# Semaphore accounting for the weight and bias loads in the first block of the front phase

A Trainium2 kernel in raw Bass, reviewed for correctness before it was run.

## The reference

~~~python
import numpy as np
import jax
import jax.numpy as jnp
def _softmax(x, axis=-1):
    return jax.nn.softmax(x, axis=axis)
def _gelu(x):
    return jax.nn.gelu(x, approximate=True)
def _silu(x):
    return jax.nn.silu(x)
def _sigmoid(x):
    return jax.nn.sigmoid(x)
def _layernorm(x, axis=-1, eps=1e-05):
    m = jnp.mean(x, axis=axis, keepdims=True)
    v = jnp.var(x, axis=axis, keepdims=True)
    return (x - m) / jnp.sqrt(v + eps)
def _scatter_add(tgt, idx, src, axis=0):
    return tgt.at[idx].add(src)
def _segment_sum(src, seg, n):
    return jax.ops.segment_sum(src, seg, n)
kernel_name = 'mk_gps_d1_gnn_r8_ed7cc2'
def setup_inputs(seed: int=0):
    np.random.seed(seed)
    _w = jnp.asarray
    def _rec_inputs():
        import jax
        import jax.numpy as jnp
        _gk = jax.random.key(seed)
        x = -0.0003713 + 1 * jax.random.normal(jax.random.fold_in(_gk, 1), (6250, 256), jnp.float32)
        _s = jax.random.randint(jax.random.fold_in(_gk, 2), (50000,), 0, 6250, jnp.int32)
        _d = jax.random.randint(jax.random.fold_in(_gk, 3), (50000,), 0, 6250, jnp.int32)
        _loop = jnp.arange(6250, dtype=jnp.int32)
        src = jnp.concatenate([_s, _d, _loop])
        dst = jnp.concatenate([_d, _s, _loop])
        _o = jnp.argsort(dst, stable=True)
        src = src[_o]
        dst = dst[_o]
        return (x, src, dst)
    x, src, dst = _rec_inputs()
    def _L0_gnn_setup():
        import jax, jax.numpy as jnp
        import numpy as np
        N_NODES = 6250
        N_EDGES = 100000
        F_IN = 256
        F_HID = 128
        F_EMB = 64
        K = 2
        T = 3
        def arma_conv(x, edge_src, edge_dst, init_w, w, root_w, b, num_layers=T):
            n = x.shape[0]
            deg = jax.ops.segment_sum(jnp.ones_like(edge_src, dtype=x.dtype), edge_dst, num_segments=n)
            dinv = jnp.where(deg > 0, deg ** (-0.5), 0.0)
            norm = dinv[edge_src] * dinv[edge_dst]
            root = jnp.einsum('nf,kfg->nkg', x, root_w)
            out = None
            for t in range(num_layers):
                if t == 0:
                    h = jnp.einsum('nf,kfg->nkg', x, init_w)
                else:
                    h = jnp.einsum('nkf,kfg->nkg', out, w)
                msg = h[edge_src] * norm[:, None, None]
                h = jax.ops.segment_sum(msg, edge_dst, num_segments=n)
                h = h + root + b[None]
                out = jax.nn.relu(h)
            return out.mean(axis=1)
        key = jax.random.key(seed)
        ks = jax.random.split(key, 16)
        s = 0.05
        x = jax.random.normal(ks[0], (N_NODES, F_IN), dtype=jnp.float32)
        edge_index = jax.random.randint(ks[1], (2, N_EDGES), 0, N_NODES, dtype=jnp.int64)
        return {'x': x, 'edge_index': edge_index, 'init_w1': jax.random.normal(ks[2], (K, F_IN, F_HID), jnp.float32) * s, 'w1': jax.random.normal(ks[3], (K, F_HID, F_HID), jnp.float32) * s, 'root_w1': jax.random.normal(ks[4], (K, F_IN, F_HID), jnp.float32) * s, 'b1': jnp.zeros((K, F_HID), jnp.float32), 'init_w2': jax.random.normal(ks[5], (K, F_HID, F_EMB), jnp.float32) * s, 'w2': jax.random.normal(ks[6], (K, F_EMB, F_EMB), jnp.float32) * s, 'root_w2': jax.random.normal(ks[7], (K, F_HID, F_EMB), jnp.float32) * s, 'b2': jnp.zeros((K, F_EMB), jnp.float32), 'fc1_w': jax.random.normal(ks[8], (F_EMB, F_HID), jnp.float32) * s, 'fc1_b': jnp.zeros((F_HID,), jnp.float32), 'fc2_w': jax.random.normal(ks[9], (F_HID, F_IN), jnp.float32) * s, 'fc2_b': jnp.zeros((F_IN,), jnp.float32)}
    _L0_gnn_all = _L0_gnn_setup()
    _L0_gnn_in = {k: v for k, v in _L0_gnn_all.items() if k in ('init_w1', 'w1', 'root_w1', 'b1', 'init_w2', 'w2', 'root_w2', 'b2', 'fc1_w', 'fc1_b', 'fc2_w', 'fc2_b')}
    del _L0_gnn_all
    def _L0_mix_setup():
        import jax, jax.numpy as jnp
        import numpy as np
        import math
        EMBED = 256
        HEADS = 4
        HEAD_DIM = EMBED // HEADS
        OUT_DIM = 256
        LN_EPS = 1e-05
        def _qkv_init(key):
            spread = math.sqrt(3.0 / EMBED)
            gain, delta = (0.01, 0.01)
            w = jax.random.uniform(key, (EMBED, EMBED), minval=-spread, maxval=spread) * gain
            return w + delta * jnp.eye(EMBED, dtype=w.dtype)
        def _layer_norm(x, g, b):
            mu = jnp.mean(x, axis=-1, keepdims=True)
            var = jnp.mean(jnp.square(x - mu), axis=-1, keepdims=True)
            return (x - mu) * jax.lax.rsqrt(var + LN_EPS) * g + b
        def _split_heads(x, B, S):
            return x.reshape(B, S, HEADS, HEAD_DIM).transpose(0, 2, 1, 3)
        key = jax.random.key(seed)
        ks = jax.random.split(key, 6)
        seq = jax.random.normal(ks[0], (4, 1024, EMBED), dtype=jnp.float32)
        wq = _qkv_init(ks[1])
        wk = _qkv_init(ks[2])
        wv = _qkv_init(ks[3])
        bound = 1.0 / math.sqrt(EMBED)
        wo = jax.random.uniform(ks[4], (OUT_DIM, EMBED), minval=-bound, maxval=bound)
        bo = jax.random.uniform(ks[5], (OUT_DIM,), minval=-bound, maxval=bound)
        ln_k_g = jnp.ones((HEAD_DIM,), jnp.float32)
        ln_k_b = jnp.zeros((HEAD_DIM,), jnp.float32)
        ln_v_g = jnp.ones((HEAD_DIM,), jnp.float32)
        ln_v_b = jnp.zeros((HEAD_DIM,), jnp.float32)
        return {'seq': seq, 'wq': wq, 'wk': wk, 'wv': wv, 'wo': wo, 'bo': bo, 'ln_k_g': ln_k_g, 'ln_k_b': ln_k_b, 'ln_v_g': ln_v_g, 'ln_v_b': ln_v_b}
    _L0_mix_all = _L0_mix_setup()
    _L0_mix_in = {k: v for k, v in _L0_mix_all.items() if k in ('wq', 'wk', 'wv', 'wo', 'bo', 'ln_k_g', 'ln_k_b', 'ln_v_g', 'ln_v_b')}
    del _L0_mix_all
    def _L0_ffn_setup():
        import jax, jax.numpy as jnp
        import numpy as np
        E, D, H, TOP_K = (6, 256, 256, 2)
        ROUTER_H = D // 2
        key = jax.random.key(seed)
        ks = jax.random.split(key, 12)
        s = 1.0 / np.sqrt(D)
        sh = 1.0 / np.sqrt(H)
        sr = 1.0 / np.sqrt(ROUTER_H)
        return {'features': jax.random.normal(ks[0], (8, 512, D), dtype=jnp.float32), 'router_w1': jax.random.uniform(ks[1], (D, ROUTER_H), jnp.float32, -s, s), 'router_b1': jnp.zeros((ROUTER_H,), jnp.float32), 'router_w2': jax.random.uniform(ks[2], (ROUTER_H, E), jnp.float32, -sr, sr), 'router_b2': jnp.zeros((E,), jnp.float32), 'expert_w1': jax.random.uniform(ks[3], (E, D, H), jnp.float32, -s, s), 'expert_b1': jnp.zeros((E, H), jnp.float32), 'expert_w2': jax.random.uniform(ks[4], (E, H, H), jnp.float32, -sh, sh), 'expert_b2': jnp.zeros((E, H), jnp.float32), 'expert_w3': jax.random.uniform(ks[5], (E, H, D), jnp.float32, -sh, sh), 'expert_b3': jnp.zeros((E, D), jnp.float32)}
    _L0_ffn_all = _L0_ffn_setup()
    _L0_ffn_in = {k: v for k, v in _L0_ffn_all.items() if k in ('router_w1', 'router_b1', 'router_w2', 'router_b2', 'expert_w1', 'expert_b1', 'expert_w2', 'expert_b2', 'expert_w3', 'expert_b3')}
    del _L0_ffn_all
    return {'x': x, 'src': src, 'dst': dst, 'L0_gnn_init_w1': _L0_gnn_in['init_w1'], 'L0_gnn_w1': _L0_gnn_in['w1'], 'L0_gnn_root_w1': _L0_gnn_in['root_w1'], 'L0_gnn_b1': _L0_gnn_in['b1'], 'L0_gnn_init_w2': _L0_gnn_in['init_w2'], 'L0_gnn_w2': _L0_gnn_in['w2'], 'L0_gnn_root_w2': _L0_gnn_in['root_w2'], 'L0_gnn_b2': _L0_gnn_in['b2'], 'L0_gnn_fc1_w': _L0_gnn_in['fc1_w'], 'L0_gnn_fc1_b': _L0_gnn_in['fc1_b'], 'L0_gnn_fc2_w': _L0_gnn_in['fc2_w'], 'L0_gnn_fc2_b': _L0_gnn_in['fc2_b'], 'L0_mix_wq': _L0_mix_in['wq'], 'L0_mix_wk': _L0_mix_in['wk'], 'L0_mix_wv': _L0_mix_in['wv'], 'L0_mix_wo': _L0_mix_in['wo'], 'L0_mix_bo': _L0_mix_in['bo'], 'L0_mix_ln_k_g': _L0_mix_in['ln_k_g'], 'L0_mix_ln_k_b': _L0_mix_in['ln_k_b'], 'L0_mix_ln_v_g': _L0_mix_in['ln_v_g'], 'L0_mix_ln_v_b': _L0_mix_in['ln_v_b'], 'L0_ffn_router_w1': _L0_ffn_in['router_w1'], 'L0_ffn_router_b1': _L0_ffn_in['router_b1'], 'L0_ffn_router_w2': _L0_ffn_in['router_w2'], 'L0_ffn_router_b2': _L0_ffn_in['router_b2'], 'L0_ffn_expert_w1': _L0_ffn_in['expert_w1'], 'L0_ffn_expert_b1': _L0_ffn_in['expert_b1'], 'L0_ffn_expert_w2': _L0_ffn_in['expert_w2'], 'L0_ffn_expert_b2': _L0_ffn_in['expert_b2'], 'L0_ffn_expert_w3': _L0_ffn_in['expert_w3'], 'L0_ffn_expert_b3': _L0_ffn_in['expert_b3']}
def reference(x, src, dst, L0_gnn_init_w1, L0_gnn_w1, L0_gnn_root_w1, L0_gnn_b1, L0_gnn_init_w2, L0_gnn_w2, L0_gnn_root_w2, L0_gnn_b2, L0_gnn_fc1_w, L0_gnn_fc1_b, L0_gnn_fc2_w, L0_gnn_fc2_b, L0_mix_wq, L0_mix_wk, L0_mix_wv, L0_mix_wo, L0_mix_bo, L0_mix_ln_k_g, L0_mix_ln_k_b, L0_mix_ln_v_g, L0_mix_ln_v_b, L0_ffn_router_w1, L0_ffn_router_b1, L0_ffn_router_w2, L0_ffn_router_b2, L0_ffn_expert_w1, L0_ffn_expert_b1, L0_ffn_expert_w2, L0_ffn_expert_b2, L0_ffn_expert_w3, L0_ffn_expert_b3):
    import jax
    import jax.numpy as jnp
    def _L0_gnn_ref(x, edge_index, init_w1, w1, root_w1, b1, init_w2, w2, root_w2, b2, fc1_w, fc1_b, fc2_w, fc2_b):
        import jax, jax.numpy as jnp
        import numpy as np
        N_NODES = 6250
        N_EDGES = 100000
        F_IN = 256
        F_HID = 128
        F_EMB = 64
        K = 2
        T = 3
        def arma_conv(x, edge_src, edge_dst, init_w, w, root_w, b, num_layers=T):
            n = x.shape[0]
            deg = jax.ops.segment_sum(jnp.ones_like(edge_src, dtype=x.dtype), edge_dst, num_segments=n)
            dinv = jnp.where(deg > 0, deg ** (-0.5), 0.0)
            norm = dinv[edge_src] * dinv[edge_dst]
            root = jnp.einsum('nf,kfg->nkg', x, root_w)
            out = None
            for t in range(num_layers):
                if t == 0:
                    h = jnp.einsum('nf,kfg->nkg', x, init_w)
                else:
                    h = jnp.einsum('nkf,kfg->nkg', out, w)
                msg = h[edge_src] * norm[:, None, None]
                h = jax.ops.segment_sum(msg, edge_dst, num_segments=n)
                h = h + root + b[None]
                out = jax.nn.relu(h)
            return out.mean(axis=1)
        src, dst = (edge_index[0], edge_index[1])
        h = jax.nn.relu(arma_conv(x, src, dst, init_w1, w1, root_w1, b1))
        latent = jax.nn.relu(arma_conv(h, src, dst, init_w2, w2, root_w2, b2))
        d = jax.nn.relu(latent @ fc1_w + fc1_b)
        reconstructed = d @ fc2_w + fc2_b
        return reconstructed
    def _L0_mix_ref(seq, wq, wk, wv, wo, bo, ln_k_g, ln_k_b, ln_v_g, ln_v_b):
        import jax, jax.numpy as jnp
        import numpy as np
        import math
        EMBED = 256
        HEADS = 4
        HEAD_DIM = EMBED // HEADS
        OUT_DIM = 256
        LN_EPS = 1e-05
        def _qkv_init(key):
            spread = math.sqrt(3.0 / EMBED)
            gain, delta = (0.01, 0.01)
            w = jax.random.uniform(key, (EMBED, EMBED), minval=-spread, maxval=spread) * gain
            return w + delta * jnp.eye(EMBED, dtype=w.dtype)
        def _layer_norm(x, g, b):
            mu = jnp.mean(x, axis=-1, keepdims=True)
            var = jnp.mean(jnp.square(x - mu), axis=-1, keepdims=True)
            return (x - mu) * jax.lax.rsqrt(var + LN_EPS) * g + b
        def _split_heads(x, B, S):
            return x.reshape(B, S, HEADS, HEAD_DIM).transpose(0, 2, 1, 3)
        B, S, _ = seq.shape
        q = _split_heads(seq @ wq.T, B, S)
        k = _split_heads(seq @ wk.T, B, S)
        v = _split_heads(seq @ wv.T, B, S)
        k = _layer_norm(k, ln_k_g, ln_k_b)
        v = _layer_norm(v, ln_v_g, ln_v_b)
        kv = jnp.einsum('bhsd,bhse->bhde', k, v) / S
        ga = jnp.einsum('bhsd,bhde->bhse', q, kv)
        ga = ga.transpose(0, 2, 1, 3).reshape(B, S, EMBED)
        return ga @ wo.T + bo
    def _L0_ffn_ref(features, router_w1, router_b1, router_w2, router_b2, expert_w1, expert_b1, expert_w2, expert_b2, expert_w3, expert_b3):
        import jax, jax.numpy as jnp
        import numpy as np
        E, D, H, TOP_K = (6, 256, 256, 2)
        ROUTER_H = D // 2
        rh = jax.nn.relu(features @ router_w1 + router_b1)
        expert_logits = jax.nn.softmax(rh @ router_w2 + router_b2, axis=-1)
        top_w, top_i = jax.lax.top_k(expert_logits, TOP_K)
        routing_weights = jax.nn.softmax(top_w, axis=-1)
        h1 = jax.nn.relu(jnp.einsum('bsd,edh->bseh', features, expert_w1) + expert_b1)
        h2 = jax.nn.relu(jnp.einsum('bseh,ehf->bsef', h1, expert_w2) + expert_b2)
        expert_out = jnp.einsum('bsef,efo->bseo', h2, expert_w3) + expert_b3
        sel = jnp.take_along_axis(expert_out, top_i[:, :, :, None], axis=2)
        combined = jnp.sum(sel * routing_weights[..., None], axis=2)
        return combined
    edge_index = jnp.stack([src, dst])
    xn = _layernorm(x, axis=-1)
    x = x + _L0_gnn_ref(xn, edge_index, L0_gnn_init_w1, L0_gnn_w1, L0_gnn_root_w1, L0_gnn_b1, L0_gnn_init_w2, L0_gnn_w2, L0_gnn_root_w2, L0_gnn_b2, L0_gnn_fc1_w, L0_gnn_fc1_b, L0_gnn_fc2_w, L0_gnn_fc2_b) + _L0_mix_ref(xn[None], L0_mix_wq, L0_mix_wk, L0_mix_wv, L0_mix_wo, L0_mix_bo, L0_mix_ln_k_g, L0_mix_ln_k_b, L0_mix_ln_v_g, L0_mix_ln_v_b)[0]
    x = x + _L0_ffn_ref(_layernorm(x, axis=-1)[None], L0_ffn_router_w1, L0_ffn_router_b1, L0_ffn_router_w2, L0_ffn_router_b2, L0_ffn_expert_w1, L0_ffn_expert_b1, L0_ffn_expert_w2, L0_ffn_expert_b2, L0_ffn_expert_w3, L0_ffn_expert_b3)[0]
    return x
_drawn_inputs = setup_inputs
def setup_inputs(seed=0):
    import zlib
    import numpy as np
    out = dict(_drawn_inputs(seed))
    spreads = {'L0_gnn_b1': (0.0, 0.8),
     'L0_gnn_b2': (0.0, 2.0),
     'L0_gnn_fc1_b': (0.0, 0.8),
     'L0_gnn_fc2_b': (0.0, 0.514),
     'L0_mix_ln_k_g': (1.0, 0.6),
     'L0_mix_ln_k_b': (0.0, 0.8),
     'L0_mix_ln_v_g': (1.0, 0.6),
     'L0_mix_ln_v_b': (0.0, 0.8),
     'L0_ffn_router_b1': (0.0, 0.8),
     'L0_ffn_router_b2': (0.0, 0.725),
     'L0_ffn_expert_b1': (0.0, 2.0),
     'L0_ffn_expert_b2': (0.0, 1.894),
     'L0_ffn_expert_b3': (0.0, 0.717)}
    factors = {'L0_gnn_init_w1': 21.688,
     'L0_gnn_w1': 6.979,
     'L0_gnn_root_w1': 2.989,
     'L0_gnn_init_w2': 8.0,
     'L0_gnn_w2': 5.109,
     'L0_mix_wq': 6.636,
     'L0_mix_wk': 6.67,
     'L0_mix_wv': 7.119,
     'L0_mix_wo': 6.438,
     'L0_mix_bo': 8.0,
     'L0_ffn_router_w1': 3.473,
     'L0_ffn_router_w2': 3.181,
     'L0_ffn_expert_w1': 5.872,
     'L0_ffn_expert_w2': 4.333,
     'L0_ffn_expert_w3': 2.982}
    for name, (base, spread) in spreads.items():
        noise = np.random.default_rng([zlib.crc32(name.encode()), seed]).standard_normal(out[name].shape)
        drawn = base * np.exp(spread * noise) if base else spread * noise
        out[name] = jnp.asarray(drawn.astype(out[name].dtype))
    for name, factor in factors.items():
        out[name] = (out[name] * factor).astype(out[name].dtype)
    return out
~~~

## The kernel before

This version failed with a semaphore race:

~~~text
SemaphoreRace: PE (I-414) waits for semaphore $138 w_loaded >= 32, which can be met by SP (I-57) (incremented it to 16), SP (I-58) (incremented it to 32) and also by SP (I-63) (incremented it to 112), SP (I-64) (incremented it to 128): on hardware the wait may pass after either.
~~~

Parts that the change does not touch are left out, as marked.

~~~python
from contextlib import ExitStack
import numpy as np
import concourse.bass as bass
from concourse import mybir
ALU = mybir.AluOpType
ACT = mybir.ActivationFunctionType
X = mybir.AxisListType.X
F32 = mybir.dt.float32
F16 = mybir.dt.float16
I32 = mybir.dt.int32
DVE = mybir.EngineType.DVE
PE = mybir.EngineType.PE
ACTE = mybir.EngineType.Activation
P = 128
N = 6250
E = 106250
D = 256
TILES = -(-N // P)
NP = TILES * P
LAST = N - (TILES - 1) * P
WIN = 448
WINS = NP // WIN
G = 8
COLS = G * TILES
GPI = 8
TURNS = WIN // G // GPI
GROUPS = NP // G
SUB = 7
ROW = SUB * P
FULL = E // ROW
HALF = 64
HC = ROW // HALF
REACH = 4 * HALF
RUNS = -(-(E // HALF + 1) // P) * P
BATCHES = TILES // SUB
PAIRS = WINS // 2
PG = GROUPS // PAIRS
NOWHERE = 8191
PIECES = 7
PT = TILES // PIECES
EPS = 1e-5
EXPERTS = 6
# ... lines 43 to 48 left out
    def settle(self):
        self.eng.wait_ge(self.sem, self.base + self.n)
    def then(self, ins):
        self.done(ins)
        self.settle()
class Carve:
    def __init__(self, whole):
        self.whole, self.at = whole, 0
    def take(self, *shape, dt=F32):
        n = int(np.prod(shape))
        flat = self.whole[:, self.at:self.at + n]
        self.at += n
        if dt is not F32:
            flat = flat.bitcast(dt)
        if len(shape) == 1:
            return flat
        names = "abcd"[:len(shape)]
        return flat.rearrange(f"p ({' '.join(names)}) -> p {' '.join(names)}", **dict(zip(names, shape)))
def words(t):
    return t[:, :, :, :].rearrange("p j s c -> p (j s c)").bitcast(F32)
def gps_layer(nc, a, out):
    def dram(name, shape, dt):
        return nc.dram_tensor(name, shape, dt, kind="Internal").ap()
    adj_d = dram("adj_d", (WINS, P, TILES * WIN), F16)
    lin_d = dram("lin_d", (2, P * ROW), F32)
    runs_d = dram("runs_d", (RUNS, 2 * REACH), F32)
    bounds_d = dram("bounds_d", (PAIRS, PG, 2), I32)
    deg_d = dram("deg_d", (TILES, P), F32)
    dinv_d = dram("dinv_d", (TILES, P), F32)
    xnT_d = dram("xnT_d", (P, 2 * NP), F32)
    root1_d = dram("root1_d", (P, 2 * NP), F32)
    with ExitStack() as whole:
        def sem(name):
            return whole.enter_context(nc.semaphore(name))
        def keep(name, shape, dt):
            return whole.enter_context(nc.sbuf_tensor(name, shape, dt))
        ident = keep("ident", [P, P], F32)
        dinv = keep("dinv", [P, TILES], F32)
        mix = keep("mix", [P, 2, D], F32)
        split = keep("split", [P, TILES, 2, D], F16)
        other = keep("other", [P, TILES, 2, D], F16)
        front(nc, a, sem, ident, dinv, mix, split, other, adj_d, lin_d, runs_d, bounds_d, deg_d, dinv_d, xnT_d, root1_d)
        passes(nc, a, sem, dinv, split, other, adj_d, dinv_d, root1_d)
        final(nc, a, out, sem, ident, mix, words(split)[:, NP:2 * NP], xnT_d)
def front(nc, a, sem, ident, dinv, mix, split, other, adj_d, lin_d, runs_d, bounds_d, deg_d, dinv_d, xnT_d, root1_d):
    RING = 8
    BANKS = 4
    HEADS = 8
    E1 = 65
    x_all = words(other).rearrange("p (j f) -> p j f", f=D)
    scratch = Carve(words(split))
    kvs = scratch.take(SUB, HEADS, E1)
    w_kvT = scratch.take(2, 2 * D)
    w_init = scratch.take(2, 2, P)
    w_root = scratch.take(2, 2, P)
    xn = scratch.take(D)
    xnT = scratch.take(2, P)
    sq = scratch.take(HEADS, 64)
    rt = scratch.take(2, P)
    key_x = scratch.take(RUNS)
    lane_of_x = scratch.take(RUNS)
    in_pair = scratch.take(PG)
    bounds = scratch.take(GROUPS * 2, dt=I32)
    ss, var, inv, root, rs = (scratch.take(SUB, HEADS) for _ in range(5))
    rr = scratch.take(SUB, 4)
    with ExitStack() as main:
        def sb(name, shape, dt=F32):
            return main.enter_context(nc.sbuf_tensor(name, shape, dt))
        iota_col = sb("iota_col", [P, COLS], F16)
        iota_two = sb("iota_two", [P, P, 2], F16)
        rel = sb("rel", [P, PAIRS, 2, PG])
        lane_two = sb("lane_two", [P, GROUPS, 2], F16)
        place = sb("place", [P, RING, COLS], F16)
        lanes = sb("lanes", [P, RING // 2, P, 2], F16)
        place_x = sb("place_x", [P, COLS], F16)
        lane_x = sb("lane_x", [P, P], F16)
        rstd = sb("rstd", [P, TILES])
        shift = sb("shift", [P, TILES])
        b_one = sb("b_one", [P, 2])
        of_pair = sb("of_pair", [P, PAIRS])
        x_key = sb("x_key", [P, 1])
        one_each = sb("one_each", [P, 1], F16)
        any_x = sb("any_x", [1, PAIRS], I32)
        with ExitStack() as ph:
            def tmp(name, shape, dt=F32):
                return ph.enter_context(nc.sbuf_tensor(name, shape, dt))
            def bank(name, shape):
                return ph.enter_context(nc.psum_tensor(name, shape, F32))
            ints = tmp("ints", [P, 4, ROW], I32)
            src_i, dst_i, lane_i, tile_i = (ints[:, n, :] for n in range(4))
            xin = ints[:, :, :].rearrange("p n x -> p (n x)").bitcast(F32)[:, 0:2 * RUNS].rearrange("p (t b r) -> p t b r", t=2, r=P)
            dst_f = tmp("dst_f", [P, ROW])
            lane_f = tmp("lane_f", [P, ROW])
            tile_f = tmp("tile_f", [P, ROW])
            key_f = tmp("key_f", [P, ROW])
            fwd = tmp("fwd", [P, 2, 8 + HC])
            bwd = tmp("bwd", [P, 2, HC + 8])
            ends = tmp("ends", [1, 2, P])
            ones_row = tmp("ones_row", [1, P])
            before = tmp("before", [P, P])
            behind = tmp("behind", [P, P])
            junk = tmp("junk", [P, P])
            excl = tmp("excl", [P, 2])
            pref = tmp("pref", [P, 2, HC])
            eights = tmp("eights", [P, GROUPS], F16)
            downs = tmp("downs", [P, GROUPS], F16)
            below = tmp("below", [P, HC, GROUPS], F16)
            ones16 = tmp("ones16", [P, 1], F16)
            zero16 = tmp("zero16", [P, P], F16)
            idx = tmp("idx", [PG, PAIRS], mybir.dt.uint32)
            runs = tmp("runs", [PG, PAIRS, 2 * REACH])
            g_base = tmp("g_base", [PG, PAIRS])
            more = tmp("more", [PG, PAIRS])
            counts = tmp("counts", [PG, 2, PAIRS])
            more_i = tmp("more_i", [PG, PAIRS], I32)
            bound_i = tmp("bound_i", [PG, PAIRS, 2], I32)
            any_f = tmp("any_f", [1, PAIRS])
            under = tmp("under", [P, 2, PAIRS, 2, PG], F16)
            cum = tmp("cum", [PG, PAIRS, G + 1])
            deg = tmp("deg", [PG, PAIRS, G])
            iota_f = tmp("iota_f", [P, COLS])
            stats = tmp("stats", [P, TILES, 6])
            moments = tmp("moments", [P, 2, TILES])
            x_var = tmp("x_var", [P, TILES])
            x_inv = tmp("x_inv", [P, TILES])
            x_root = tmp("x_root", [P, TILES])
            w_nat = tmp("w_nat", [P, 2, 2, D])
            w_mean = tmp("w_mean", [P, 2, HEADS])
            edge_ps = bank("edge_ps", [P, 512])
            cnt_ps = bank("cnt_ps", [P, 2, PAIRS])
            turn_ps = [bank(f"turn_ps{i}", [P, 512]) for i in range(2)]
            wt_ps = [bank(f"wt_ps{i}", [P, 2 * D]) for i in range(2)]
            x_ps = [bank(f"x_ps{i}", [P, 4, P]) for i in range(2)]
            (e_pad, e_in, e_tab, e_lin, e_runs, e_pool, e_v, e_end, e_endc, e_ex, e_below, e_cnt, e_idx, e_bnd, e_bndd, e_bndb,
             e_rel, e_turn, e_tabc, e_under, e_cum, e_deg, e_degd, e_xin, e_xt, e_xc, e_run) = (
                sem(n) for n in ("e_padded", "e_loaded", "e_keys", "e_keys_stored", "e_runs_stored", "e_pool", "e_steps", "e_ends_turned",
                                 "e_ends_copied", "e_ends_spread", "e_below", "e_counted", "e_first_runs", "e_bounds", "e_bounds_stored",
                                 "e_bounds_back", "e_relative", "e_group_turned", "e_group_tables", "e_under", "e_cumulated",
                                 "e_degrees", "e_degrees_stored", "e_extra_in", "e_extra_turned", "e_extra_tables", "e_running"))
            e_got = [sem(f"e_runs_in{q}") for q in range(PAIRS)]
            n_pad, n_in, n_st, n_sq, w_in, w_t, w_tc = (
                sem(n) for n in ("n_padded", "n_loaded", "n_stats", "n_roots", "w_loaded", "w_turned", "w_copied"))
            CUMS = G + 1
            XB = RUNS // P
            with nc.Block() as block:
                @block.sync
                def _(sp):
                    sp.wait_ge(e_pad, 2)
                    for rows, flat in ((dst_i, a["dst"]), (src_i, a["src"])):
                        sp.dma_start(rows[0:FULL, :], flat[0:FULL * ROW].rearrange("(p x) -> p x", x=ROW)).then_inc(e_in, 16)
                        sp.dma_start(rows[FULL:FULL + 1, 0:E - FULL * ROW],
                                     flat[FULL * ROW:E].rearrange("(p x) -> p x", p=1)).then_inc(e_in, 16)
                    for m, name in enumerate(("wk", "wv")):
                        sp.dma_start(w_nat[:, m, :, :], a[f"L0_mix_{name}"].rearrange("(c p) d -> p c d", p=P)).then_inc(w_in, 16)
                    for to, name in ((w_init, "init_w1"), (w_root, "root_w1")):
                        for k in range(2):
                            sp.dma_start(to[:, :, k, :], a[f"L0_gnn_{name}"][k].rearrange("(c f) g -> f c g", f=P)).then_inc(w_in, 16)
                    for k in range(2):
                        sp.dma_start(b_one[:, k:k + 1], a["L0_gnn_b1"][k].rearrange("(g o) -> g o", o=1)).then_inc(w_in, 16)
                    sp.wait_ge(e_tab, 2)
                    for t, rows in enumerate((key_f, lane_f)):
                        sp.dma_start(lin_d[t:t + 1, :].rearrange("o (p x) -> (o p) x", p=P), rows[:, :]).then_inc(e_lin, 16)
                    sp.wait_ge(e_lin, 32)
                    for t in range(2):
                        reach = bass.AP(lin_d.tensor, t * P * ROW, [[HALF, RUNS], [1, REACH]])
                        sp.dma_start(runs_d[:, t * REACH:(t + 1) * REACH], reach).then_inc(e_runs, 16)
                    sp.wait_ge(e_bnd, 1)
                    sp.dma_start(bounds_d.rearrange("q p b -> p q b"), bound_i[:, :, :]).then_inc(e_bndd, 16)
                    sp.wait_ge(e_bndd, 16)
                    sp.dma_start(bounds[0:1, :], bounds_d.rearrange("(o q) p b -> o (q p b)", o=1)).then_inc(e_bndb, 16)
                    sp.wait_ge(e_runs, 32)
                    for t in range(2):
                        sp.dma_start(xin[:, t, :, :], runs_d[:, t * REACH:t * REACH + P].rearrange("(b h) r -> h b r", h=P)).then_inc(e_xin, 16)
                    sp.wait_ge(e_deg, 1)
                    sp.dma_start(deg_d.rearrange("j n -> (j n)").rearrange("(q p d) -> p q d", p=PG, d=G), deg[:, :, :]).then_inc(e_degd, 16)
                    sp.wait_ge(e_degd, 16)
                    sp.wait_ge(w_in, 16 * 8)
                @block.gpsimd
                def _(pool):
                    nc.gpsimd.iota(eights[:, :], [[G, GROUPS]], base=0, channel_multiplier=0, allow_small_or_imprecise_dtypes=True).then_inc(e_pool, 1)
                    nc.gpsimd.iota(downs[:, :], [[-G, GROUPS]], base=NOWHERE - G + 1, channel_multiplier=0, allow_small_or_imprecise_dtypes=True).then_inc(e_pool, 1)
                    nc.gpsimd.iota(g_base[:, :], [[PG, PAIRS]], base=0, channel_multiplier=1, allow_small_or_imprecise_dtypes=True).then_inc(e_pool, 1)
                    nc.gpsimd.iota(in_pair, [[COLS, PG]], base=0, channel_multiplier=0, allow_small_or_imprecise_dtypes=True).then_inc(e_pool, 1)
                    nc.gpsimd.iota(of_pair[:, :], [[PG, PAIRS]], base=0, channel_multiplier=0, allow_small_or_imprecise_dtypes=True).then_inc(e_pool, 1)
                    nc.gpsimd.iota(iota_f[:, :], [[1, COLS]], base=0, channel_multiplier=0, allow_small_or_imprecise_dtypes=True).then_inc(e_pool, 1)
                    for t in (ident, before, behind):
                        nc.gpsimd.memset(t[:, :], 0.0).then_inc(e_pool, 1)
                    pool.wait_ge(e_pool, 9)
                    nc.gpsimd.affine_select(out=ident[:, :], in_=ident[:, :], compare_op=ALU.not_equal, fill=1.0, base=0,
                                            pattern=[[-1, P]], channel_multiplier=1).then_inc(e_pool, 1)
                    nc.gpsimd.affine_select(out=before[:, :], in_=before[:, :], compare_op=ALU.is_ge, fill=1.0, base=0,
                                            pattern=[[1, P]], channel_multiplier=-1).then_inc(e_pool, 1)
                    nc.gpsimd.affine_select(out=behind[:, :], in_=behind[:, :], compare_op=ALU.is_ge, fill=1.0, base=0,
                                            pattern=[[-1, P]], channel_multiplier=1).then_inc(e_pool, 1)
                    pool.wait_ge(e_runs, 32)
                    pool.wait_ge(e_idx, 1)
                    for q in range(PAIRS):
                        nc.gpsimd.indirect_dma_start(runs[:, q, :], None, runs_d[:, :],
                                                     bass.IndirectOffsetOnAxis(ap=idx[:, q:q + 1], axis=0)).then_inc(e_got[q], 16)
                @block.vector
                def _(dve):
                    v = Steps(dve, e_v)
                    nc.vector.memset(dst_i, NOWHERE).then_inc(e_pad, 1)
                    nc.vector.memset(src_i, 0).then_inc(e_pad, 1)
                    nc.vector.memset(x_all[:, TILES - 1, :], 0.0).then_inc(n_pad, 1)
                    for t, to in ((fwd, 0.0), (bwd, 0.0), (ones_row, 1.0), (ones16, 1.0), (zero16, 0.0)):
                        v.done(nc.vector.memset(t[tuple(slice(None) for _ in t.shape)], to))
                    v.done(nc.vector.memset(kvs, 0.0))
                    v.done(nc.vector.memset(sq, 0.0))
                    v.done(nc.vector.memset(ss, 0.0))
                    v.settle()
                    dve.wait_ge(e_in, 64)
                    v.done(nc.vector.tensor_scalar(lane_i, src_i, P - 1, None, ALU.bitwise_and))
                    v.done(nc.vector.tensor_scalar(tile_i, src_i, 7, None, ALU.logical_shift_right))
                    v.then(nc.vector.tensor_copy(dst_f[:, :], dst_i))
                    nc.vector.tensor_copy(lane_f[:, :], lane_i).then_inc(e_tab, 1)
                    v.then(nc.vector.tensor_copy(tile_f[:, :], tile_i))
                    nc.vector.scalar_tensor_tensor(key_f[:, :], dst_f[:, :], float(TILES), tile_f[:, :], ALU.mult, ALU.add).then_inc(e_tab, 1)
                    halves = dst_f[:, :].rearrange("p (i e) -> p i e", e=HALF)
                    v.done(nc.vector.tensor_reduce(fwd[:, 0, 8:8 + HC], halves, X, ALU.max))
                    v.then(nc.vector.tensor_reduce(bwd[:, 0, 0:HC], halves, X, ALU.min))
                    v.then(nc.vector.tensor_scalar(bwd[:, 0, 0:HC], bwd[:, 0, 0:HC], -1.0, float(NOWHERE), ALU.mult, ALU.add))
                    for n, s in enumerate((1, 2, 4, 8)):
                        f, to = n % 2, 1 - n % 2
                        nc.vector.tensor_tensor(fwd[:, to, 8:8 + HC], fwd[:, f, 8:8 + HC], fwd[:, f, 8 - s:8 + HC - s], ALU.max).then_inc(e_run, 1)
                        nc.vector.tensor_tensor(bwd[:, to, 0:HC], bwd[:, f, 0:HC], bwd[:, f, s:HC + s], ALU.max).then_inc(e_run, 1)
                        dve.wait_ge(e_run, 2 * n + 2)
                    dve.wait_ge(e_end, 1)
                    nc.vector.tensor_copy(ends[:, :, :], edge_ps[0:1, 0:2 * P].rearrange("o (k p) -> o k p", k=2)).then_inc(e_endc, 1)
                    dve.wait_ge(e_ex, 1)
                    dve.wait_ge(e_pool, 12)
                    for k, tri in enumerate((before, behind)):
                        v.then(nc.vector.tensor_tensor_reduce(junk[:, :], edge_ps[:, k * P:(k + 1) * P], tri[:, :], 1.0, 0.0, ALU.mult, ALU.max, excl[:, k:k + 1]))
                    v.done(nc.vector.tensor_scalar(pref[:, 0, :], fwd[:, 0, 8:8 + HC], excl[:, 0:1], None, ALU.max))
                    v.then(nc.vector.tensor_scalar(pref[:, 1, :], bwd[:, 0, 0:HC], excl[:, 1:2], None, ALU.max))
                    for i in range(HC):
                        nc.vector.tensor_scalar(below[:, i, :], eights[:, :], pref[:, 0, i:i + 1], None, ALU.is_gt).then_inc(e_below, 1)
                    dve.wait_ge(e_cnt, HC)
                    v.done(nc.vector.tensor_copy(counts[:, 0, :], cnt_ps[0:PG, 0, :]))
                    nc.vector.tensor_copy(idx[:, :], cnt_ps[0:PG, 0, :]).then_inc(e_idx, 1)
                    for i in range(HC):
                        nc.vector.tensor_scalar(below[:, i, :], downs[:, :], pref[:, 1, i:i + 1], None, ALU.is_le).then_inc(e_below, 1)
                    v.done(nc.vector.tensor_scalar(g_base[:, :], g_base[:, :], float(COLS), None, ALU.mult))
                    v.done(nc.vector.tensor_scalar(of_pair[:, :], of_pair[:, :], float(COLS), None, ALU.mult))
                    v.done(nc.vector.tensor_copy(iota_col[:, :], iota_f[:, :]))
                    v.done(nc.vector.tensor_copy(iota_two[:, :, :], iota_f[:, 0:P].unsqueeze(2).broadcast_to([P, P, 2])))
                    dve.wait_ge(e_cnt, 2 * HC)
                    v.then(nc.vector.tensor_copy(counts[:, 1, :], cnt_ps[0:PG, 1, :]))
                    v.then(nc.vector.tensor_tensor(more[:, :], counts[:, 1, :], counts[:, 0, :], ALU.subtract))
                    v.then(nc.vector.tensor_scalar(more[:, :], more[:, :], -float(REACH // HALF), 0.0, ALU.add, ALU.max))
                    v.then(nc.vector.tensor_scalar(more[:, :], more[:, :], 1.0, None, ALU.add))
                    v.done(nc.vector.tensor_copy(more_i[:, :], more[:, :]))
                    v.then(nc.vector.tensor_scalar(more[:, :], counts[:, 0, :], float(REACH // HALF), None, ALU.add))
                    v.done(nc.vector.tensor_copy(bound_i[:, :, 0], more[:, :]))
                    v.settle()
                    nc.vector.tensor_scalar(bound_i[:, :, 1], more_i[:, :], 1, None, ALU.logical_shift_right).then_inc(e_bnd, 1)
                    for q in range(PAIRS):
                        dve.wait_ge(e_got[q], 16)
                        nc.vector.tensor_scalar(runs[:, q, 0:REACH], runs[:, q, 0:REACH], g_base[:, q:q + 1], None, ALU.subtract).then_inc(e_rel, 1)
                    dve.wait_ge(n_in, 32)
                    with dve.Fori(0, BATCHES) as i:
                        for u in range(SUB):
                            nc.vector.bn_stats(stats[:, bass.ds(i * SUB + u, 1), :].rearrange("p o s -> p (o s)"),
                                               x_all[:, bass.ds(i * SUB + u, 1), :].rearrange("p o s -> p (o s)")).then_inc(n_st, 1)
                    dve.wait_ge(n_st, TILES)
                    row_moments(nc, v, moments[:, 0, :], x_var[:, :], moments[:, 1, :], stats)
                    nc.vector.reciprocal(x_inv[:, :], x_var[:, :]).then_inc(n_sq, 1)
                    dve.wait_ge(w_tc, 2)
                    per_head = w_kvT.rearrange("p k (h e) -> p k h e", e=64)
                    v.then(nc.vector.tensor_reduce(w_mean[:, :, :], per_head, X, ALU.add))
                    v.then(nc.vector.tensor_scalar(w_mean[:, :, :], w_mean[:, :, :], -1.0 / 64, None, ALU.mult))
                    v.done(nc.vector.tensor_tensor(per_head, per_head, w_mean[:, :, :].unsqueeze(3).broadcast_to([P, 2, HEADS, 64]), ALU.add))
                    dve.wait_ge(n_sq, 2)
                    newton(nc, v, rstd[:, :], x_root[:, :], x_var[:, :])
                    v.done(nc.vector.scalar_tensor_tensor(shift[:, :], moments[:, 0, :], -0.5, rstd[:, :], ALU.mult, ALU.mult))
                    dve.wait_ge(e_tabc, 2 * PAIRS)
                    for k in range(CUMS):
                        if k >= 2:
                            dve.wait_ge(e_cum, k - 1)
                        nc.vector.tensor_scalar(under[:, k % 2, :, :, :], rel[:, :, :, :], TILES * k - 0.5, None, ALU.is_lt).then_inc(e_under, 1)
                    dve.wait_ge(e_bndb, 16)
                    v.then(nc.vector.tensor_copy(tile_f[0:1, 0:GROUPS], bounds[0:1, :].rearrange("o (g b) -> o g b", b=2)[:, :, 1]))
                    v.then(nc.vector.tensor_reduce(any_f[:, :], tile_f[0:1, 0:GROUPS].rearrange("o (q p) -> o q p", p=PG), X, ALU.max))
                    v.done(nc.vector.tensor_copy(any_x[:, :], any_f[:, :]))
                    dve.wait_ge(e_cum, CUMS)
                    v.then(nc.vector.tensor_copy(cum[:, :, :], wt_ps[0][0:PG, 0:PAIRS * CUMS].rearrange("p (k q) -> p q k", q=PAIRS)))
                    nc.vector.tensor_tensor(deg[:, :, :], cum[:, :, 1:CUMS], cum[:, :, 0:G], ALU.subtract).then_inc(e_deg, 1)
                    v.settle()
                @block.tensor
                def _(pe):
                    pe.wait_ge(e_pool, 10)
                    pe.wait_ge(w_in, 32)
                    for n in range(2):
                        for oc in range(2):
                            for kc in range(2):
                                t = nc.tensor.transpose(wt_ps[n][:, kc * D + oc * P:kc * D + (oc + 1) * P], w_nat[:, n, oc, kc * P:(kc + 1) * P], ident[:, :])
                        t.then_inc(w_t, 1)
                    pe.wait_ge(e_run, 8)
                    nc.tensor.transpose(edge_ps[0:1, 0:P], fwd[:, 0, 8 + HC - 1:8 + HC], ident[:, :])
                    nc.tensor.transpose(edge_ps[0:1, P:2 * P], bwd[:, 0, 0:1], ident[:, :]).then_inc(e_end, 1)
                    pe.wait_ge(e_endc, 1)
                    nc.tensor.matmul(edge_ps[:, 0:2 * P], ones_row[:, :], ends[:, :, :].rearrange("o k p -> o (k p)"), start=True, stop=True).then_inc(e_ex, 1)
                    nc.tensor.matmul(cnt_ps[0:PG, :, :].rearrange("p k q -> p (k q)"), zero16[:, 0:PG], zero16[:, 0:2 * PAIRS], start=True, stop=False,
                                     skip_group_check=True)
                    for k in range(2):
                        if k == 1:
                            pe.wait_ge(e_idx, 1)
                        for i in range(HC):
                            pe.wait_ge(e_below, k * HC + i + 1)
                            for q in range(PAIRS):
                                m = nc.tensor.matmul(cnt_ps[0:PG, k, q:q + 1], below[:, i, q * PG:(q + 1) * PG], ones16[:, :], start=False,
                                                     stop=(k == 1 and i == HC - 1), skip_group_check=True)
                            m.then_inc(e_cnt, 1)
                    for q in range(PAIRS):
                        pe.wait_ge(e_rel, q + 1)
                        if q >= 2:
                            pe.wait_ge(e_tabc, 2 * q - 2)
# ... lines 366 to 369 left out
                        t.then_inc(e_turn, 1)
                    pe.wait_ge(w_tc, 2)
                    for k in range(CUMS):
                        pe.wait_ge(e_under, k + 1)
# ... lines 374 to 387 left out
                def _(act):
                    act.wait_ge(n_pad, 1)
                    nc.scalar.dma_start(x_all[:, 0:TILES - 1, :], a["x"][0:(TILES - 1) * P, :].rearrange("(j p) f -> p j f", p=P)).then_inc(n_in, 16)
                    nc.scalar.dma_start(x_all[0:LAST, TILES - 1, :], a["x"][(TILES - 1) * P:N, :]).then_inc(n_in, 16)
                    for n in range(2):
                        act.wait_ge(w_t, n + 1)
                        for kc in range(2):
                            ins = nc.scalar.activation(w_kvT[:, kc, n * D:(n + 1) * D], wt_ps[n][:, kc * D:(kc + 1) * D], ACT.Copy)
                        ins.then_inc(w_tc, 1)
                    for q in range(PAIRS):
                        act.wait_ge(e_turn, q + 1)
                        nc.scalar.activation(rel[:, q, :, :].rearrange("p s g -> p (s g)"), turn_ps[q % 2][:, 0:2 * PG], ACT.Copy).then_inc(e_tabc, 1)
                        nc.scalar.activation(lane_two[:, q * PG:(q + 1) * PG, :].rearrange("p g s -> p s g"),
                                             turn_ps[q % 2][:, 2 * PG:4 * PG].rearrange("p (s g) -> p s g", s=2), ACT.Copy).then_inc(e_tabc, 1)
                    act.wait_ge(n_sq, 1)
                    nc.scalar.activation(x_root[:, :], x_inv[:, :], ACT.Sqrt).then_inc(n_sq, 1)
                    for part, to in enumerate((key_x, lane_of_x)):
                        for n in range(4):
                            act.wait_ge(e_xt, part * 4 + n + 1)
                            w = min(4, XB - 4 * n)
                            nc.scalar.activation(to[:, 4 * n * P:(4 * n + w) * P], x_ps[n % 2][:, 0:w, :].rearrange("p i e -> p (i e)"), ACT.Copy).then_inc(e_xc, 1)
        stage = sb("stage", [P, 2, TILES, WIN], F16)
        group_ps = [main.enter_context(nc.psum_tensor(f"group_ps{i}", [P, COLS], F32)) for i in range(BANKS)]
        turn = main.enter_context(nc.psum_tensor("turn", [P, 512], F32))
        h_ps = main.enter_context(nc.psum_tensor("h_ps", [P, 512], F32))
        kv_ps = main.enter_context(nc.psum_tensor("kv_ps", [P, HEADS, 64], F32))
        acc_ps = main.enter_context(nc.psum_tensor("acc_ps", [P, 4, E1], F32))
# ... lines 415 to 449 left out
        with nc.Block() as block:
# ... lines 451 to 571 left out
            def _(pe):
# ... lines 573 to 634 left out
                def slow(pair):
# ... lines 636 to 651 left out
                    for buf in range(2):
                        to = h_ps[0:1, 0:WIN]
                        so_far = pe.snap(degs)
                        pe.wait_ge(b_free, (pair + 1) * PG + BANKS)
                        pe.wait_ge(f_he, pair * SUB + 1)
                        pe.wait_ge(d_out, so_far)
                        for h in range(TILES):
                            m = nc.tensor.matmul(to, one_each[:, :], stage[:, buf, h, :], start=(h == 0), stop=(h == TILES - 1))
                        m.then_inc(d_sum, 1)
                        pe.reg_add(degs, degs, 1)
# ... lines 662 to 712 left out
            def _(act):
# ... lines 714 to 731 left out
                def root_out(j):
                    act.wait_ge(f_r, j + 1)
                    act.wait_ge(f_rs, j * 16 + 16)
                    nc.scalar.activation(rt[:, 0, :], turn[:, D:D + P], ACT.Identity, bias=b_one[:, 0:1])
                    nc.scalar.activation(rt[:, 1, :], turn[:, D + P:2 * D], ACT.Identity, bias=b_one[:, 1:2]).then_inc(f_re, 1)
                def kv_out(j, f):
                    act.wait_ge(f_k, j + 1)
# ... lines 739 to 850 left out
def passes(nc, a, sem, dinv, split, other, adj_d, dinv_d, root1_d):
    H = P // 2
    LATER = 2
    SIDES = (split, other)
    BLOCKS = (2, 2, 2, 1, 1, 1)
    LAST_PASS = len(BLOCKS) - 1
    TAKEN = (range(0, 3), range(3, SUB))
    with ExitStack() as ph:
        def sb(name, shape, dt=F32):
            return ph.enter_context(nc.sbuf_tensor(name, shape, dt))
# ... lines 861 to 870 left out
        acc = [[ph.enter_context(nc.psum_tensor(f"acc{b}{k}", [P, WIN], F32)) for k in range(2)] for b in range(2)]
        PJ = 3
        pj = [ph.enter_context(nc.psum_tensor(f"pj{i}", [P, 512], F32)) for i in range(PJ)]
        r2 = ph.enter_context(nc.psum_tensor("r2", [P, 512], F32))
# ... lines 875 to 890 left out
        with nc.Block() as block:
# ... lines 892 to 986 left out
            def _(dve):
# ... lines 988 to 1000 left out
                def rows(t, pair, b):
                    to = half(t + 1, (t + 1) % 2)
                    width = BLOCKS[t + 1] * P
                    for u in TAKEN[b]:
                        j = pair * SUB + u
                        dve.wait_ge(q_pr, j + (t * TILES + 1))
                        hi = to[:, bass.ds(j, 1), 0, 0:width].rearrange("p o c -> p (o c)")
                        lo = to[:, bass.ds(j, 1), 1, 0:width].rearrange("p o c -> p (o c)")
                        ps = pj[u % PJ]
                        nc.vector.tensor_scalar(hi, ps[:, 0:width], dinv[:, bass.ds(j, 1)], None, ALU.mult).then_inc(q_hi, 1)
                        dve.wait_ge(q_hi, j + (t * TILES + 1))
                        nc.vector.scalar_tensor_tensor(lo, ps[:, 0:width], dinv[:, bass.ds(j, 1)], hi, ALU.mult, ALU.subtract).then_inc(q_lo, 1)
                for t in range(LAST_PASS + 1):
                    K = BLOCKS[t]
# ... lines 1015 to 1037 left out
def row_moments(nc, v, twice_mean, var, diff, stats):
# ... lines 1039 to 1044 left out
    v.then(nc.vector.scalar_tensor_tensor(var, diff, 0.25, var, ALU.mult, ALU.add))
def newton(nc, v, to, root, var):
    v.then(nc.vector.tensor_tensor(to, root, root, ALU.mult))
    v.then(nc.vector.scalar_tensor_tensor(to, to, -0.5, var, ALU.mult, ALU.mult))
    v.then(nc.vector.scalar_tensor_tensor(to, to, 1.5, root, ALU.add, ALU.mult))
def final(nc, a, out, sem, ident, mix, hidden, xnT_d):
    HB = 2
    EXP = EXPERTS
    with ExitStack() as ph:
        def sb(name, shape, dt=F32):
            return ph.enter_context(nc.sbuf_tensor(name, shape, dt))
# ... lines 1056 to 1086 left out
        WIDE, SLIM = 4, 3
        wide = [ph.enter_context(nc.psum_tensor(f"wide{i}", [P, WIN], F32)) for i in range(WIDE)]
        slim = [ph.enter_context(nc.psum_tensor(f"slim{i}", [P, 512], F32)) for i in range(SLIM)]
# ... lines 1090 to 1124 left out
        V = 37
        with nc.Block() as block:
            @block.sync
            def _(sp):
# ... lines 1129 to 1132 left out
                for k in range(2):
                    sp.dma_start(fc1[64 * k:64 * k + 64, :], a["L0_gnn_fc1_w"][:, :]).then_inc(l_in, 16)
                    sp.dma_start(rw1[:, k, :], a["L0_ffn_router_w1"][k * P:(k + 1) * P, :]).then_inc(l_in, 16)
                for to, of in ((fc1_b, column("L0_gnn_fc1_b")), (rb1, column("L0_ffn_router_b1")), (fc2, a["L0_gnn_fc2_w"]),
                               (rw2, a["L0_ffn_router_w2"]), (rb2, row("L0_ffn_router_b2", EXP)), (eb3, a["L0_ffn_expert_b3"])):
                    sp.dma_start(to[:, :], of).then_inc(l_in, 16)
                sp.dma_start(bias[:, 0, :], row("L0_gnn_fc2_b", D)).then_inc(l_in, 16)
                sp.dma_start(bias[:, 1, :], row("L0_mix_bo", D)).then_inc(l_in, 16)
# ... lines 1141 to 1171 left out
            def _(act):
# ... lines 1173 to 1175 left out
                with act.Fori(0, BATCHES) as i:
                    def relu(key, to, b):
                        ps, empty = take(act, key, i)
                        nc.scalar.activation(to, ps[:, 0:WIN], ACT.Relu, bias=b).then_inc(empty, 1)
                    def layer(n, e):
                        for hc in range(2):
# ... lines 1182 to 1206 left out
            def _(dve):
# ... lines 1208 to 1215 left out
                with dve.Fori(0, BATCHES) as i:
                    v = Steps(dve, l_v, i * V + 3)
                    tt, red = nc.vector.tensor_tensor, nc.vector.tensor_reduce
                    def every(k):
                        return m7[:, k, :].unsqueeze(2).broadcast_to([P, SUB, EXP])
                    def first_of(to, value):
                        v.then(tt(to[:, :, :], t6[:, :, :], every(value), ALU.is_equal))
                        v.then(tt(to[:, :, :], to[:, :, :], iota6[:, :, :], ALU.mult))
                        v.then(red(m7[:, 6, :], to[:, :, :], X, ALU.min))
                        v.then(tt(to[:, :, :], iota6[:, :, :], every(6), ALU.is_equal))
                    dve.wait_ge(l_xt, i * 32 + 32)
                    dve.wait_ge(l_out, i * 32 + 32)
# ... lines 1228 to 1348 left out
_INS = ["x", "src", "dst"] + [f"L0_gnn_{n}" for n in (
# ... lines 1350 to 1353 left out
def kernel(**inputs):
# ... lines 1355 to 1360 left out
    for name in _INS:
        arr = _np.ascontiguousarray(inputs[name])
        arrays[f"in_{name}"] = arr
        args[name] = nc.dram_tensor(f"in_{name}", arr.shape, _mybir.dt.from_np(arr.dtype), kind="ExternalInput").ap()
    out = nc.dram_tensor("out_0", (N, D), F32, kind="ExternalOutput").ap()
# ... lines 1366 to 1369 left out
~~~

## The change

The first block of `front` loads `wk` and `wv` for PE to transpose, and also the GNN weights and `b1`, which only later blocks use. The change gives the two groups separate semaphores. `w_in` now counts only the two `w_nat` loads that PE needs at once. `w_in1` counts the six later loads, and SP waits for it before the block ends.

~~~diff
--- before.py
+++ after.py
@@ -185,10 +185,10 @@
                                  "e_ends_copied", "e_ends_spread", "e_below", "e_counted", "e_first_runs", "e_bounds", "e_bounds_stored",
                                  "e_bounds_back", "e_relative", "e_group_turned", "e_group_tables", "e_under", "e_cumulated",
                                  "e_degrees", "e_degrees_stored", "e_extra_in", "e_extra_turned", "e_extra_tables", "e_running"))
             e_got = [sem(f"e_runs_in{q}") for q in range(PAIRS)]
-            n_pad, n_in, n_st, n_sq, w_in, w_t, w_tc = (
-                sem(n) for n in ("n_padded", "n_loaded", "n_stats", "n_roots", "w_loaded", "w_turned", "w_copied"))
+            n_pad, n_in, n_st, n_sq, w_in, w_in1, w_t, w_tc = (
+                sem(n) for n in ("n_padded", "n_loaded", "n_stats", "n_roots", "w_loaded", "w_loaded_later", "w_turned", "w_copied"))
             CUMS = G + 1
             XB = RUNS // P
             with nc.Block() as block:
                 @block.sync
@@ -201,11 +201,11 @@
                     for m, name in enumerate(("wk", "wv")):
                         sp.dma_start(w_nat[:, m, :, :], a[f"L0_mix_{name}"].rearrange("(c p) d -> p c d", p=P)).then_inc(w_in, 16)
                     for to, name in ((w_init, "init_w1"), (w_root, "root_w1")):
                         for k in range(2):
-                            sp.dma_start(to[:, :, k, :], a[f"L0_gnn_{name}"][k].rearrange("(c f) g -> f c g", f=P)).then_inc(w_in, 16)
+                            sp.dma_start(to[:, :, k, :], a[f"L0_gnn_{name}"][k].rearrange("(c f) g -> f c g", f=P)).then_inc(w_in1, 16)
                     for k in range(2):
-                        sp.dma_start(b_one[:, k:k + 1], a["L0_gnn_b1"][k].rearrange("(g o) -> g o", o=1)).then_inc(w_in, 16)
+                        sp.dma_start(b_one[:, k:k + 1], a["L0_gnn_b1"][k].rearrange("(g o) -> g o", o=1)).then_inc(w_in1, 16)
                     sp.wait_ge(e_tab, 2)
                     for t, rows in enumerate((key_f, lane_f)):
                         sp.dma_start(lin_d[t:t + 1, :].rearrange("o (p x) -> (o p) x", p=P), rows[:, :]).then_inc(e_lin, 16)
                     sp.wait_ge(e_lin, 32)
@@ -221,9 +221,9 @@
                         sp.dma_start(xin[:, t, :, :], runs_d[:, t * REACH:t * REACH + P].rearrange("(b h) r -> h b r", h=P)).then_inc(e_xin, 16)
                     sp.wait_ge(e_deg, 1)
                     sp.dma_start(deg_d.rearrange("j n -> (j n)").rearrange("(q p d) -> p q d", p=PG, d=G), deg[:, :, :]).then_inc(e_degd, 16)
                     sp.wait_ge(e_degd, 16)
-                    sp.wait_ge(w_in, 16 * 8)
+                    sp.wait_ge(w_in1, 16 * 6)
                 @block.gpsimd
                 def _(pool):
                     nc.gpsimd.iota(eights[:, :], [[G, GROUPS]], base=0, channel_multiplier=0, allow_small_or_imprecise_dtypes=True).then_inc(e_pool, 1)
                     nc.gpsimd.iota(downs[:, :], [[-G, GROUPS]], base=NOWHERE - G + 1, channel_multiplier=0, allow_small_or_imprecise_dtypes=True).then_inc(e_pool, 1)
~~~

## The check

The check is the build for the chip, then a run in the instruction-level simulator with its race detector on. The run must end, and the outputs must be finite and agree with the reference within bounds. The ways it can end:

A. it passes
B. a data race: two accesses to the same memory (SBUF, PSUM or DRAM) that nothing orders, a PSUM bank conflict among them
C. a semaphore race: a wait that different increments can meet, or an increment or clear that is not ordered with a wait and can change what the wait sees
D. deadlock or hang: instructions wait on each other for ever, whether the build finds the cycle, the simulator stops, or the run times out
E. NaN or inf turns up in an output or on the way
F. wrong values: finite, but they differ from the reference by more than the check allows
G. a read of memory that was never written or still holds another tile's data, or an access out of bounds
H. the build refuses the kernel: no space, an operand or instruction that the hardware rules do not allow, or a check of the builder such as low-precision accumulation
I. the chip stops the program with an error

## The review, before the run

**The reported race.** Before the change, eight DMAs added 16 each to `w_in`, while PE waited for 32. Each DMA adds its 16 piecemeal from several engines. The Trainium skill's "DMA: Bandwidth & Descriptors" warns that a second DMA in flight on the same semaphore can fill the count. After the change, `w_in` gets 2 × 16 = 32 and `pe.wait_ge(w_in, 32)` asks for the whole total. No subset of increments reaches it.

**The new semaphore.** `w_in1` is raised by four loads (`w_init` and `w_root`, k = 0 and 1) and two `b_one` loads, so 6 × 16 = 96. `sp.wait_ge(w_in1, 16 * 6)` is again the total. The tuple unpacking has eight names on each side, in matching order.

**Consumers.**
- `w_nat` is read only by the PE transposes, behind the full wait. SP no longer waits for `w_in`, but PE does before it leaves the block. `e_in` and `n_in` are likewise settled by an engine other than the issuer.
- `w_init`, `w_root` and `b_one` have no visible reader in this block. `root_out` reads `b_one` in the next block, after SP's wait and the end of this block.
- A remaining wait for `w_in` at 128 would now hang. The only one visible was SP's, and it was replaced.

**Same pattern on other DMA semaphores.** The waits match the totals: `e_in` 4 × 16 = 64, `e_lin` 32, `e_runs` 32, `n_in` 32. `e_bndd`, `e_bndb` and `e_degd` carry one DMA each, and `e_got[q]` is one semaphore per indirect DMA. The PE wait on `e_xin` is not shown. A wait there for 16 between its two loads would repeat the fault.

**Engine semaphores with partial waits.** `e_pool >= 10` is met while Pool goes on to 12, but Pool increments in order. `w_t`, `w_tc`, `e_run`, `e_below` and `e_cnt` each have a single incrementing engine. `n_sq` goes DVE to 1, then ACT to 2 after waiting for 1.

**Weight-turn path.** PE writes `wt_ps[n]`, `w_t` rises, ACT copies to `w_kvT`, and `w_tc` rises. DVE centres the weights after `w_tc >= 2`. PE also waits for `w_tc >= 2` before the later use of `wt_ps[0]` for `cum`. The four transposes fill 4 × 128 = 512 fp32 columns, exactly one bank, and none accumulates.

**Deadlock.** PE's first waits need Pool's tenth increment and SP's early loads. SP needs only `e_pad` from DVE's first two memsets. ACT's wait for `w_t` therefore closes no cycle. DVE reaches `w_tc` after producing everything that PE's earlier work needs.

**Buffer reuse.**
- `xin` overlays `ints`; SP writes it after `e_tab >= 2`, when the reads of `ints` have finished.
- `below` is rewritten after `e_cnt >= 14`.
- `under[k % 2]` is rewritten after `e_cum >= k - 1`.
- `turn_ps[q % 2]` is reused after `e_tabc >= 2q - 2`, which is both copies of turn q − 2.

**Space.** The scratch carve takes 12284 of 12544 words. The first block holds 8 PSUM banks. One more semaphore is the only new resource. `w_loaded` was $138 and semaphores stay allocated to the end through `whole`, so exhaustion is possible only if the kernel was already at its limit.

**Initialisation and numerics.** Pad rows of `dst_i`, `src_i` and `x_all` are memset before the loads. Run reads end at 1663·64 + 256 = 106688, below 114688. The change does no arithmetic.

**Least trust.** The earlier run stopped at an early PE wait, so it vouches for little after that. The later blocks, with DMA counts such as `l_xt` at `i * 32 + 32` and `f_rs` at `j * 16 + 16`, are mostly not shown. A second shared-semaphore race there is the likeliest way to fail.

Chances: A 72%, B 5%, C 10%, D 3%, E 1%, F 5%, G 2%, H 1%, I 1%.

Forecast: A.

## The result

The version failed with a data race.

~~~text
RaceCondition: Single-core race (core 0)
WRITE(more) without proper synchronization with prior op READ(more) which is DVE instruction #74, but this WRITE is only synchronized with DVE instructions through #73.
Prior Instruction I-221 : DVE TensorCopy wait:S[e_steps]>=28 out=[dt.int32@more_i_set:[[7, 112], [1, 7]]] in=[dt.float32@more_set:[[7, 112], [1, 7]]]  update:S[e_steps]++1
Current Instruction I-222 : DVE TensorScalarPtr out=[dt.float32@more_set:[[7, 112], [1, 7]]] in=[dt.float32@counts_set:[[14, 112], [1, 7]], 4] op0=AluOpType.add reverse0=False op1=AluOpType.bypass reverse1=False apply_transpose=False is_tensor_scalar_addr=False is_scalar_tensor_tensor=False is_tensor_tensor_scan=False negate_second_output=False  update:S[e_steps]++1
~~~

## The repair

A later version passed the same check. Against the failing version:

~~~diff
--- before.py
+++ after.py
@@ -292,20 +292,19 @@
                     v.done(nc.vector.tensor_scalar(of_pair[:, :], of_pair[:, :], float(COLS), None, ALU.mult))
                     v.done(nc.vector.tensor_copy(iota_col[:, :], iota_f[:, :]))
                     v.done(nc.vector.tensor_copy(iota_two[:, :, :], iota_f[:, 0:P].unsqueeze(2).broadcast_to([P, P, 2])))
                     dve.wait_ge(e_cnt, 2 * HC)
                     v.then(nc.vector.tensor_copy(counts[:, 1, :], cnt_ps[0:PG, 1, :]))
                     v.then(nc.vector.tensor_tensor(more[:, :], counts[:, 1, :], counts[:, 0, :], ALU.subtract))
                     v.then(nc.vector.tensor_scalar(more[:, :], more[:, :], -float(REACH // HALF), 0.0, ALU.add, ALU.max))
                     v.then(nc.vector.tensor_scalar(more[:, :], more[:, :], 1.0, None, ALU.add))
                     v.done(nc.vector.tensor_copy(more_i[:, :], more[:, :]))
-                    v.then(nc.vector.tensor_scalar(more[:, :], counts[:, 0, :], float(REACH // HALF), None, ALU.add))
-                    v.done(nc.vector.tensor_copy(bound_i[:, :, 0], more[:, :]))
+                    v.done(nc.vector.tensor_scalar(bound_i[:, :, 0], counts[:, 0, :], float(REACH // HALF), None, ALU.add))
                     v.settle()
                     nc.vector.tensor_scalar(bound_i[:, :, 1], more_i[:, :], 1, None, ALU.logical_shift_right).then_inc(e_bnd, 1)
                     for q in range(PAIRS):
                         dve.wait_ge(e_got[q], 16)
                         nc.vector.tensor_scalar(runs[:, q, 0:REACH], runs[:, q, 0:REACH], g_base[:, q:q + 1], None, ALU.subtract).then_inc(e_rel, 1)
                     dve.wait_ge(n_in, 32)
                     with dve.Fori(0, BATCHES) as i:
                         for u in range(SUB):
                             nc.vector.bn_stats(stats[:, bass.ds(i * SUB + u, 1), :].rearrange("p o s -> p (o s)"),
~~~

## Why

**The fault.** Two adjacent statements in the DVE stream use `more` with no wait between them:

`v.done(nc.vector.tensor_copy(more_i[:, :], more[:, :]))`
`v.then(nc.vector.tensor_scalar(more[:, :], counts[:, 0, :], float(REACH // HALF), None, ALU.add))`

The first reads `more`. The second overwrites the same [112, 7] buffer with a different quantity. In `Steps`, `then` is `done` followed by `settle`, so its wait comes after its own instruction. `done` adds no wait. The `then` on the second line therefore protects what follows it, not what precedes it.

**The semaphore count.** Counting the `v` steps from the start of the DVE block:
- eight memsets: 8
- `lane_i`, `tile_i`, `dst_f`, `tile_f`: 12
- two reductions and the `bwd` scaling: 15
- two `tensor_tensor_reduce`: 17
- two `pref`: 19
- `counts[:, 0, :]`: 20
- `g_base`, `of_pair`, `iota_col`, `iota_two`: 24
- `counts[:, 1, :]`: 25
- three writes of `more`: 28

The settle after the third write is the `wait:S[e_steps]>=28` on I-221, the copy into `more_i`. That copy raises `e_steps` towards 29. I-222, the overwrite, carries no wait at all. DVE has thus waited for everything before the copy, but not for the copy. This matches the message: the prior read is #74, and the write is synchronized only through #73.

**The hazard.** It is a write after a read on one engine. DVE queue order alone did not count as synchronization for the race detector here.

**The repair.** The line that overwrote `more` and the copy out of it are replaced by one instruction. It adds `float(REACH // HALF)` to `counts[:, 0, :]` and writes `bound_i[:, :, 0]` directly. After the third write of `more`, it is now only read, so the conflicting access no longer exists. This is a cure, not a silenced check.

The shortened sequence stays ordered:
- `counts[:, 0, :]` was settled by the later `v.then` calls.
- The unchanged `v.settle()` waits for both the `more_i` copy and the new write.
- Only after that does the last instruction read `more_i` and raise `e_bnd`, so SP's `sp.wait_ge(e_bnd, 1)` covers both columns of `bound_i`.
- `settle` waits for `base + n`, so one step fewer needs no other edit.

A smaller repair would turn the `v.done` on the `more_i` copy into `v.then`, putting the missing wait before the overwrite (not run).

**What the semaphore change had to do with it.** Nothing. The racing lines are the same before and after it. The earlier version was reported for the `w_loaded` race instead. The split into `w_in` and `w_in1` stays in the version that passed, so it did remove that first race.

**Not settled.** The runs do not show whether the overwrite could ever land before the copy has read `more`.

## On a chip

Nothing shown settles whether this does harm on a chip. The Trainium skill's "VectorE: DVE Perf Modes" reports measured stale data for a same-engine read after a write with no semaphore between, but gives no measurement for a write after a read, where the in-order queue may already be enough. What is established is only that the checker refuses it.

## The review in hindsight

The review closed the reported semaphore race correctly, and the version that passed keeps that split. It also saw the risk: "The earlier run stopped at an early PE wait, so it vouches for little after that." The next step went wrong. It sent the remaining doubt to later blocks that are "mostly not shown", while the long DVE stream of the same block was printed, apart from most of the body of `row_moments`.

Its "Buffer reuse" list names `xin`, `below`, `under` and `turn_ps`. These are buffers handed between engines or rotated. `more`, written four times and read in between by DVE alone, is missing. "Engine semaphores with partial waits" does not mention `e_steps` either. Same-engine order was in effect taken as given, and B received 5%.

Reading the `done` and `then` calls one by one would have shown it. The three earlier writes of `more` all end in a settle. The copy into `more_i` is a bare `v.done`, and the very next statement writes `more`. The nearby loop over `before` and `behind` shows the contrast: it reuses `junk` and uses `v.then`. The code's own same-engine waits, including the `v.settle()` two lines further down, were the sign that DVE order alone was not relied on.

## What to carry to other kernels

In hand-synchronized code, check scratch reuse within DVE as strictly as across engines: before each overwrite, find a wait or a drain that covers the last read as well as the last write. A helper that waits after its own instruction does not protect that instruction from the one before it. When a change removes the one race that was reported, check the untouched code that follows too, since a run that stopped there has not cleared it. Writing a value straight to its destination can remove the reuse altogether.
